# A change to a kernel

A Trainium2 kernel in Tile for eight cores. Each change is traced through the code before it is run; then its result is given, and at the end why.

## The inputs

From the reference program:

~~~python
kernel_name = 'mk_adj_resnorm_d2_adj_512_050c91'
_drawn_inputs = setup_float32
def setup_float32(seed: int = 0):
    np.random.seed(seed)
    _w = jnp.asarray
    def _rec_inputs():
        import jax
        import jax.numpy as jnp
        _gk = jax.random.key(0)
        x = -0.0002928 + 1 * jax.random.normal(jax.random.fold_in(_gk, 1), (3327, 512), jnp.float32)
        _a = jax.random.bernoulli(jax.random.fold_in(_gk, 2), 0.00961827, (3327, 3327))
        _af = _a.astype(jnp.float32)
        adj = _af
        return x, adj
    x, adj = _rec_inputs()
    def _L0_gnn_setup():
        import jax, jax.numpy as jnp
        import numpy as np
        N = 8192
        D = 512
        L = 2
        NEG_SLOPE = 0.01
        def _gat_layer(x, W, adj):
            proj = x @ W
            Wh, Ws = jnp.split(proj, 2, axis=-1)
            scores = Wh @ Ws.T
            a = jax.nn.softmax(scores, axis=-1) * adj
            out = a @ Wh
            out = out + x
            return jax.nn.leaky_relu(out, NEG_SLOPE)
        key = jax.random.key(0)
        k1, k2, k3 = jax.random.split(key, 3)
        inputs = jax.random.normal(k1, (N, D), dtype=jnp.float32)
        adj = jax.random.randint(k2, (N, N), 0, 2).astype(jnp.float32)
        W_stack = jax.random.normal(k3, (L, D, 2 * D), dtype=jnp.float32) * (1.0 / np.sqrt(D))
        return {'inputs': inputs, 'adj': adj, 'W_stack': W_stack}
    _L0_gnn_all = _L0_gnn_setup()
    _L0_gnn_in = {k: v for k, v in _L0_gnn_all.items() if k in ('W_stack', )}
    del _L0_gnn_all
    def _L1_gnn_setup():
        import jax, jax.numpy as jnp
        import numpy as np
        def _bin_sign(v):
            return jnp.sign(v)
        def _bin_sign_z(v):
            return jnp.maximum(jnp.sign(v), 0.0)
        key = jax.random.key(0)
        k1, k2, k3 = jax.random.split(key, 3)
        N, D_IN, D_OUT = (8192, 512, 512)
        x = jax.random.normal(k1, (N, D_IN), dtype=jnp.float32)
        support = jax.random.uniform(k2, (N, N), dtype=jnp.float32)
        weight = jax.random.normal(k3, (D_OUT, D_IN), dtype=jnp.float32)
        return {'x': x, 'support': support, 'weight': weight}
    _L1_gnn_all = _L1_gnn_setup()
    _L1_gnn_in = {k: v for k, v in _L1_gnn_all.items() if k in ('weight', )}
    del _L1_gnn_all
    return {
        "x": x,
        "adj": adj,
        "L0_gnn_W_stack": _L0_gnn_in["W_stack"],
        "L1_gnn_weight": _L1_gnn_in["weight"],
    }
def setup_float32(seed=0):
    import zlib
    import numpy as np
    out = dict(_drawn_inputs(seed))
    spreads = {}
    factors = {}
    for name, (base, spread) in spreads.items():
        noise = np.random.default_rng([zlib.crc32(name.encode()), seed]).standard_normal(out[name].shape)
        drawn = base * np.exp(spread * noise) if base else spread * noise
        out[name] = jnp.asarray(drawn.astype(out[name].dtype))
    for name, factor in factors.items():
        out[name] = (out[name] * factor).astype(out[name].dtype)
    return out
def setup_inputs():
    return {k: jnp.asarray(v).astype(jnp.bfloat16) for k, v in setup_float32(0).items()}
~~~

## The kernel

This version passes the check below. Parts that the changes do not touch are left out, as marked.

~~~python
import concourse.bass as bass
from concourse import mybir
from concourse.masks import make_identity
from concourse.kernels.custom_comms.operand import DstId, remote_transfer
from concourse.libnrt import PhysicalAddress, get_dma_mask_from_physical, logical_to_physical_core_id
BF = mybir.dt.bfloat16
F32 = mybir.dt.float32
F16 = mybir.dt.float16
ALU = mybir.AluOpType
ACTF = mybir.ActivationFunctionType
AX = mybir.AxisListType
N, D, NR, U = 3327, 512, 8, 416
NT = 26
GROUPS = [list(range(8))]
I32 = mybir.dt.int32
LO, HI = 1e-25, 1e25
PACK, MAGIC = 1024.0, 1.5 * 2.0**33
COL = ((32, 128), (160, 128), (288, 128), (0, 32))
ALL = list(mybir.ALL_ENGINES)
def first_core(arm):
    base = arm.logical - arm.logical % NR
    phys = [logical_to_physical_core_id(base + r, arm.node_id_4, trn_type="TRN2") for r in range(NR)]
    masks = [get_dma_mask_from_physical(p, phys[0]) if p != phys[0] else 0 for p in phys]
    rank = arm.logical % NR
    near = sorted((r for r in range(1, NR) if phys[r] // 4 == phys[0] // 4), key=lambda r: phys[r] // 2 != phys[0] // 2)
    across = [r for r in range(1, NR) if r not in near]
    sides = [sorted(near[:2]), across[:3], sorted(near[2:] + across[3:])]
    totals = [sum(bin(masks[r]).count("1") for r in side) for side in sides]
    return rank, PhysicalAddress.from_phys(phys[0]), masks[rank], sides, totals
def steps(ranks):
    found = []
    for r in ranks:
        if found and (len(found[-1]) == 1 or r - found[-1][-1] == found[-1][1] - found[-1][0]):
            found[-1].append(r)
        else:
            found.append([r])
    return [slice(f[0], f[-1] + 1, f[1] - f[0] if len(f) > 1 else 1) for f in found]
def input_shard_spec():
    return {}
def kernel(tc, ins, outs):
# ... lines 41 to 48 left out
    with es:
        big = es.enter_context(tc.sbuf_pool(name="big", bufs=1))
        sm = es.enter_context(tc.sbuf_pool(name="sm", bufs=1))
        wk = es.enter_context(tc.sbuf_pool(name="wk", bufs=3))
        psS = es.enter_context(tc.psum_pool(name="psS", bufs=5))
        psT = es.enter_context(tc.psum_pool(name="psT", bufs=3))
        def after(a, b):
            tc.add_manual_dep(
                a.ins, b.ins.name, mybir.DependencyInfo(mybir.DependencyClass.NoSync, mybir.DependencyReason.DATA),
                reason="order on one engine",
            )
        warm = wk.tile([128, 512], BF, tag="sq", bufs=1, name="warm")
        nc.vector.memset(warm[:], 0.0)
        cold = psS.tile([128, 512], F32, tag="acc", name="acc")
        for _ in range(8):
            nc.tensor.matmul(cold[:], lhsT=warm[:, 0:128], rhs=warm[:], start=True, stop=True)
        ident = sm.tile([128, 128], BF, name="ident")
        make_identity(nc, ident[:])
        identf = sm.tile([128, 128], F32, name="identf")
        make_identity(nc, identf[:])
        ones = sm.tile([128, 128], F32, name="ones")
        nc.vector.memset(ones[:], 1.0)
        epst = sm.tile([128, 1], F32, name="epst")
        nc.vector.memset(epst[:], 1e-5)
        onesb = sm.tile([128, 128], BF, name="onesb")
        nc.vector.memset(onesb[:], 1.0)
        padm = sm.tile([128, 1], F32, name="padm")
# ... lines 76 to 80 left out
        hb = sm.tile([128, 4, D], F32, name="hb")
        xo = sm.tile([128, 4, D], BF, name="xo")
        adjr = big.tile([128, 4 * 3328], BF, tag="G", name="adjr")
        adjv = adjr[:].rearrange("p (q j) -> p q j", q=4)
# ... lines 85 to 91 left out
        for l in range(2):
            wt = sm.tile([128, 4, (2 - l) * D], BF, name=f"W{l}")
# ... lines 94 to 98 left out
        def load_adj(c):
            c0, c1 = 832 * c, min(832 * c + 832, N)
            ld(
                out=adjv[:, 0:3, c0:c1],
                in_=adj[bass.ds(row0, 384), c0:c1].rearrange("(q p) c -> p q c", p=128),
            )
        trigger = []
        def ld(**kw):
            d = nc.sync.dma_start(**kw)
            for t in trigger:
                tc.add_manual_dep(
                    d.ins, t, mybir.DependencyInfo(mybir.DependencyClass.Sync, mybir.DependencyReason.DATA),
                    reason="load queued behind the exchange",
                )
        xN = big.tile([128, NT, D], BF, tag="xN", name="xN")
        nc.gpsimd.memset(xN[96:128, 25, :], 0.0)
        wown = sm.tile([128, 2, D], BF, tag="wown", name="wown")
        nc.gpsimd.memset(wown[64:128, 1, :], 0.0)
        WB = sm.tile([128, 8, 4, 2, 64], BF, name="WB")
        def evac(i, o, a):
            if i % 2:
                nc.scalar.copy(o, a)
            else:
                nc.vector.tensor_copy(o, a)
        def transpose_sq(dst, src4):
            for c in range(4):
                pt = psT.tile([128, 512], BF, tag="tp", name="pt")
                for r in range(4):
                    nc.tensor.transpose(pt[:, 128 * r : 128 * r + 128], src4(r, c), ident[:])
                evac(c, dst[:, c, :], pt[:])
        def split(t):
            return (
                t[:, 0:1152].rearrange("p (k i) -> p k i", k=4),
                t[:, 1152:1664].rearrange("p (k i) -> p k i", k=4),
            )
        x0T = sm.tile([128, 4 * U], BF, name="x0T")
# ... lines 135 to 138 left out
        for c in range(4):
            pool, tag = (psT, "tp") if c < 3 else (psS, "acc")
            pt = pool.tile([128, 512], BF, tag=tag, name="pt")
# ... lines 142 to 147 left out
            )
        def gviews(G):
            return (
                G[:, 0:9216].rearrange("p (r k i) -> p r k i", r=8, k=4),
                G[:, 9216:13312].rearrange("p (r k i) -> p r k i", r=8, k=4),
            )
        G0 = big.tile([128, 4 * 3328], BF, tag="xT", name="G0")
        pieces0 = [
            (i0, n, own, G0[:, 32 * i0 : 32 * i0 + 32 * n].rearrange("p (r k i) -> p r k i", r=8, k=4))
            for i0, n, own in x0P
        ]
        with tc.collective(replica_groups=GROUPS, shared_outs=[G0[:]], sems=3) as cc:
# ... lines 160 to 167 left out
            for j, (_, _, _, every) in enumerate(pieces0):
                cc.wait_inc(cc.sems[j], incs[j], acquire=[every])
        ld(out=adjv[0:31, 3, 0:N], in_=adj[bass.ds(row0 + 384, 31), :])
        ld(out=adjv[31:32, 3, 0:N], in_=adj[bass.ds(rowlast, 1), :])
# ... lines 172 to 194 left out
        ROWS = (32, 160, 288)
        def at(pieces, c0):
            return [(every, c0 - i0) for i0, n, _, every in pieces if i0 <= c0 < i0 + n][0]
        def make_S(pieces):
            GL = sm.tile([128, 2, 4, 128], BF, tag="GL", name="GL")
            first = pieces[0][3]
            for t in range(2):
                nc.gpsimd.tensor_copy(
                    GL[:, t, :, :].rearrange("p k (r u) -> p k r u", u=16),
                    first[:, :, :, 16 * t : 16 * t + 16].rearrange("p r k u -> p k r u"),
                )
            def S_lhs(tt, k):
                if tt < 24:
                    every, o = at(pieces, ROWS[tt // 8])
                    return every[:, tt % 8, k, o : o + 128]
                return GL[:, tt - 24, k, :]
            return S_lhs
        WsT = sm.tile([128, 4, D], BF, tag="WsT0", name="WsT")
        adjT = big.tile([128, NT, U], BF, name="adjT")
        PmT = big.tile([128, NT, U], BF, name="PmT")
        adjL = sm.tile([128, 4, 2, 128], BF, name="adjL")
# ... lines 216 to 220 left out
        def adj_src(tt, q):
            if tt >= 24:
                return adjL[:, q, tt - 24, :]
            c = U * (tt % 8) + (0, 128, 256)[tt // 8]
            return adjv[:, q, c : c + 128]
        def load_adjT(tt):
            pt = psT.tile([128, 2, 512], BF, tag="tp", name="pt")
            for u in range(2):
                for q, (i0, m) in enumerate(COL):
                    nc.tensor.transpose(pt[:, u, i0 : i0 + m], adj_src(tt + u, q), ident[:, 0:m])
            nc.scalar.copy(adjT[:, tt : tt + 2, :], pt[:, :, 0:U])
        HALF = [(0, 288), (288, 128)]
        QH = ((0, 1, 3), (2,))
        PAIRS = (0, 2, 4, 6, 8, 10, 12, 14, 24, 16, 18, 20, 22)
        def layer(l, pieces, S_lhs, xNt, adj_plan, finish, mid, ahead=None):
            def of_own(dst, wt, half_way=None):
                for e in range(4):
                    if e == 2 and half_way:
                        half_way()
                    ps = psS.tile([128, 512], F32, tag="acc", name="acc")
                    for k in range(4):
                        for i0, n, own, _ in pieces:
                            nc.tensor.matmul(
                                ps[:, i0 : i0 + n], lhsT=wt[:, k, 128 * e : 128 * e + 128], rhs=own[:, k, :],
                                start=(k == 0 and i0 == 0), stop=(k == 3), skip_group_check=True,
                            )
                    evac(e, dst[:, e, :], ps[:, 0:U])
            YT = wk.tile([128, 4, U], BF, tag="YT", bufs=1, name="YT")
            if l == 0:
                QT = wk.tile([128, 4, U], BF, tag="QT", bufs=1, name="QT")
                of_own(QT, Wt[0], lambda: transpose_sq(WsT, lambda r, c: Wt[0][:, r, D + 128 * c : D + 128 * c + 128]))
                for e in range(4):
                    ps = psS.tile([128, 512], F32, tag="acc", name="acc")
# ... lines 254 to 261 left out
            den = wk.tile([128, U], F32, tag="den", bufs=1, name="den")
            denb = wk.tile([128, U], BF, tag="denb", bufs=1, name="denb")
            negc = wk.tile([128, 2], F32, tag="negc", bufs=1, name="negc")
            masked = []
            def mask(t0):
                nc.vector.tensor_tensor(PmT[:, t0 : t0 + 2, :], PmT[:, t0 : t0 + 2, :], adjT[:, t0 : t0 + 2, :], ALU.mult)
                masked.extend((t0, t0 + 1))
            made, built = set(), set(range(0, NT, 2)) if not adj_plan else set()
            def build(t0):
                load_adjT(t0)
                built.add(t0)
                if t0 in made:
                    mask(t0)
            for t0 in adj_plan.get(-1, ()):
                build(t0)
            for i, t0 in enumerate(PAIRS):
                for tt in (t0, t0 + 1):
                    ps = psS.tile([128, 512], F32, tag="acc", name="acc")
                    for k in range(4):
                        nc.tensor.matmul(ps[:, 0:U], lhsT=S_lhs(tt, k), rhs=YT[:, k, :], start=(k == 0), stop=(k == 3))
                    if tt == 0:
                        m1 = wk.tile([128, 1], F32, tag="m1", name="m1")
                        nc.vector.tensor_reduce(out=m1[:], in_=ps[:, 0:U], axis=AX.X, op=ALU.max)
                        pm = psT.tile([128, 512], F32, tag="tp", name="pt")
                        nc.tensor.transpose(pm[0:1, 0:128], m1[:], identf[:])
                        m2 = wk.tile([1, 1], F32, tag="m2", name="m2")
                        nc.vector.tensor_reduce(out=m2[:], in_=pm[0:1, 0:128], axis=AX.X, op=ALU.max)
                        pm2 = psT.tile([128, 512], F32, tag="tp", name="pt")
# ... lines 290 to 295 left out
                Ps2 = wk.tile([128, 2, U], BF, tag="Ps", bufs=3, name="Ps")
# ... lines 297 to 311 left out
            rden = wk.tile([128, U], F32, tag="rden", bufs=1, name="rden")
            def normalizer():
                pd = psT.tile([128, 512], F32, tag="tp", name="pt")
                nc.tensor.matmul(pd[:, 0:U], lhsT=onesb[:], rhs=denb[:], start=True, stop=True)
                nc.vector.reciprocal(rden[:], pd[:, 0:U])
            fl = wk.tile([1, U], BF, tag="fl", bufs=1, name="fl")
            fl2 = wk.tile([1, U], BF, tag="sq", bufs=1, name="fl2")
            bad = wk.tile([1, 1], I32, tag="bad", bufs=1, name="bad")
            okm = wk.tile([1, 1], F32, tag="okm", bufs=1, name="okm")
            def check_den():
                nc.gpsimd.tensor_scalar(fl[:], rden[0:1, :], LO, None, ALU.is_ge)
                nc.gpsimd.tensor_scalar(fl2[:], rden[0:1, :], HI, None, ALU.is_le)
                nc.gpsimd.tensor_tensor(fl[:], fl[:], fl2[:], ALU.mult)
                nc.vector.tensor_reduce(out=okm[:], in_=fl[:], axis=AX.X, op=ALU.min)
                nc.vector.tensor_scalar(bad[:], okm[:], 0.5, None, ALU.is_lt)
            def pv(h, PxT, norm=False):
                i0, n = HALF[h]
                for k in range(4):
                    if norm and k == 2:
                        tc.mark_branch_hint_location(f"redo{l}", "LikelyTaken")
                    ps = psS.tile([128, 512], F32, tag="acc", name="acc")
                    for j, tt in enumerate(masked):
                        nc.tensor.matmul(
                            ps[:, 0:n], lhsT=xNt[:, tt, 128 * k : 128 * k + 128], rhs=PmT[:, tt, i0 : i0 + n],
                            start=(j == 0), stop=(j == NT - 1),
                        )
                    if norm and k == 0:
                        normalizer()
                        check_den()
                    if norm and k == 1:
                        mid()
                        if ahead:
                            ahead[1]()
                    nc.vector.tensor_tensor(PxT[:, k, 0:n], ps[:, 0:n], rden[:, i0 : i0 + n], ALU.mult)
            PxA = wk.tile([128, 4, 288], BF, tag="PxT", bufs=2, name="PxT")
            pv(0, PxA, True)
            flag = nc.values_load(bad[0:1, 0:1], engines=ALL)
            with tc.If(flag != 0, label=f"redo{l}"):
                mx = wk.tile([128, 8], F32, tag="mx", bufs=1, name="mx")
                mB = hb[:, 0, 0:U]
                nc.vector.memset(hb[:, 1, :], 0.0)
                with tc.For_i(0, U, 104) as c0:
                    with tc.For_i(0, 8, 1) as r:
                        ps = psT.tile([128, 512], F32, tag="tp", name="pt")
                        for k in range(4):
                            for i0, n, _, every in pieces:
                                nc.tensor.matmul(
                                    ps[0:104, i0 : i0 + n], lhsT=YT[:, k, bass.ds(c0, 104)], rhs=every[:, bass.ds(r, 1), k, :],
                                    start=(k == 0 and i0 == 0), stop=(k == 3), skip_group_check=True,
                                )
                        nc.vector.tensor_reduce(out=mx[0:104, bass.ds(r, 1)], in_=ps[0:104, 0:U], axis=AX.X, op=ALU.max)
                    mq = wk.tile([128, 1], F32, tag="mq", bufs=1, name="mq")
                    nc.vector.tensor_reduce(out=mq[0:104, :], in_=mx[0:104, :], axis=AX.X, op=ALU.max)
                    nc.vector.tensor_scalar(hb[0:104, 1, 0:104], identf[0:104, 0:104], mq[0:104, :], None, ALU.mult)
                    pb = psT.tile([128, 512], F32, tag="tp", name="pt")
                    nc.tensor.matmul(pb[:, 0:104], lhsT=ones[0:104, :], rhs=hb[0:104, 1, 0:104], start=True, stop=True)
                    nc.vector.tensor_copy(hb[:, 0, bass.ds(c0, 104)], pb[:, 0:104])
                nc.vector.memset(den[:], 0.0)
                def again(lhs, t, slot, pad=False):
                    ps = psT.tile([128, 512], F32, tag="tp", name="pt")
                    for k in range(4):
                        nc.tensor.matmul(ps[:, 0:U], lhsT=lhs(k), rhs=YT[:, k, :], start=(k == 0), stop=(k == 3))
                    sh = hb[:, 2 + slot, 0:U]
                    nc.vector.tensor_tensor(sh, ps[:, 0:U], mB, ALU.subtract)
                    if pad:
                        nc.vector.tensor_scalar(sh, sh, padm[:], None, ALU.add)
                    nc.scalar.activation(PmT[:, t, :], sh, ACTF.Exp)
                    nc.vector.tensor_tensor(den[:], den[:], PmT[:, t, :], ALU.add)
                    nc.vector.tensor_tensor(PmT[:, t, :], PmT[:, t, :], adjT[:, t, :], ALU.mult)
                with tc.For_i(0, 8, 1) as r:
                    for u in range(3):
                        every, o = at(pieces, ROWS[u])
# ... lines 384 to 389 left out
                with tc.For_i(0, 4, 1) as k:
                    ps = psT.tile([128, 512], F32, tag="tp", name="pt")
                    def one(lhsT, rhs, **kw):
                        nc.tensor.matmul(ps[:, 0:n], lhsT=lhsT, rhs=rhs, skip_group_check=True, **kw)
                    one(xNt[:, 0, bass.ds(128 * k, 128)], PmT[:, 0, i0 : i0 + n], start=True, stop=False)
                    with tc.For_i(1, NT - 1, 1) as tt:
                        one(
                            xNt[:, bass.ds(tt, 1), bass.ds(128 * k, 128)], PmT[:, bass.ds(tt, 1), i0 : i0 + n],
                            start=False, stop=False,
                        )
                    one(xNt[:, NT - 1, bass.ds(128 * k, 128)], PmT[:, NT - 1, i0 : i0 + n], start=False, stop=True)
                    nc.vector.tensor_tensor(hb[:, 2, 0:n], ps[:, 0:n], rden[:, i0 : i0 + n], ALU.mult)
                    nc.scalar.copy(PxA[:, bass.ds(k, 1), 0:n], hb[:, 2, 0:n])
            finish(0, HALF[0][0], HALF[0][1], PxA)
            PxB = wk.tile([128, 4, 288], BF, tag="PxT", bufs=2, name="PxT")
            pv(1, PxB)
            finish(1, HALF[1][0], HALF[1][1], PxB)
        x1T = sm.tile([128, 4 * U], BF, name="x1T")
        x1TA, x1TB = split(x1T)
        x1N = sm.tile([128, 4, D], BF, tag="x1N", name="x1N")
        x1NL = x1N[0:32, 3, :]
        def fin0(h, i0, n, PxT):
            dst = (x1TA, x1TB)[h]
            for e in range(4):
                ps = psS.tile([128, 512], F32, tag="acc", name="acc")
                for k in range(4):
                    nc.tensor.matmul(
                        ps[:, 0:n], lhsT=Wt[0][:, k, 128 * e : 128 * e + 128], rhs=PxT[:, k, 0:n],
                        start=(k == 0), stop=(k == 3),
                    )
                t = wk.tile([128, 288], F32, tag="t0", bufs=2, name="t0")
                for p0, np, own in x0P[:2] if h == 0 else x0P[2:]:
                    ts = slice(p0 - i0, p0 - i0 + np)
                    nc.vector.tensor_tensor(t[:, ts], ps[:, ts], own[:, e, :], ALU.add)
                nc.vector.scalar_tensor_tensor(dst[:, e, :], t[:, 0:n], 0.01, t[:, 0:n], ALU.mult, ALU.max)
            for q in QH[h]:
                c0 = COL[q][0] - i0
                pt = psT.tile([128, 512], BF, tag="tp", name="pt")
                for e in range(4):
                    nc.tensor.transpose(pt[:, 128 * e : 128 * e + 128], dst[:, e, c0 : c0 + 128], ident[:])
                evac(q, x1N[:, q, :], pt[:])
        nonbin = sm.tile([128, 13], F32, name="nonbin")
        deg = sm.tile([128, 4], F32, name="deg")
        adjw = sm.tile([128, 2], F32, name="adjw")
        bad2 = sm.tile([1, 1], I32, name="bad2")
        def binary(t0):
            junk = wk.tile([128, 2, U], BF, tag="Ps", bufs=3, name="junk")
            a = adjT[:, t0 : t0 + 2, :]
            nc.vector.scalar_tensor_tensor(
                junk[:], a, 0.0, a, ALU.not_equal, ALU.not_equal, accum_out=nonbin[:, t0 // 2 : t0 // 2 + 1]
            )
        def adj_test():
            for q in range(4):
                nc.scalar.activation(adjv[:, q, :], adjv[:, q, :], ACTF.Copy, accum_out=deg[:, q : q + 1])
            for t0 in range(0, 10, 2):
                binary(t0)
        def adj_flag():
            nc.vector.tensor_reduce(out=adjw[:, 0:1], in_=deg[:], axis=AX.X, op=ALU.max)
            nc.vector.tensor_reduce(out=adjw[:, 1:2], in_=nonbin[:], axis=AX.X, op=ALU.add)
            nc.vector.scalar_tensor_tensor(adjw[:, 0:1], adjw[:, 0:1], 255.5, adjw[:, 1:2], ALU.is_gt, ALU.add)
            pw = psT.tile([128, 512], F32, tag="tp", name="pt")
            nc.tensor.matmul(pw[:, 0:1], lhsT=ones[:], rhs=adjw[:, 0:1], start=True, stop=True)
            nc.vector.tensor_scalar(bad2[:], pw[0:1, 0:1], 0.5, None, ALU.is_gt)
        prod = []
        def share_weights():
            nc.scalar.activation(wown[64:128, 0, :], wown[64:128, 0, :], ACTF.Sign)
            nc.scalar.mul(wown[64:128, 0, 256:512], wown[64:128, 0, 256:512], 1.0 / PACK)
            wT = sm.tile([128, 2, D], BF, name="wT")
            for j in range(2):
                pt = psT.tile([128, 512], BF, tag="tp", name="pt")
                for c in range(4):
                    nc.tensor.transpose(
                        pt[:, 128 * c : 128 * c + 128], wown[:, j, 128 * c : 128 * c + 128], ident[:]
                    )
                nc.vector.tensor_copy(wT[:, j, :], pt[:])
            with tc.collective(replica_groups=GROUPS, shared_outs=[WB[:]], sems=1) as cc:
                i0 = cc.remote_dma_broadcast_einops(
                    WB[:].rearrange("p r k j d -> p r (k j d)"), wT[:, 0, :], remote_sem=cc.sems[0], repeat="R p f -> S p R f"
                )
                cc.wait_inc(cc.sems[0], i0, acquire=[WB[:]])
            prod.append(wT)
        def share_product():
            wT = prod.pop()
            ps = psT.tile([128, 512], F32, tag="tp", name="pt")
            for k in range(4):
                nc.tensor.matmul(
                    ps[:].rearrange("p (r d) -> p r d", r=8), lhsT=wT[:, 1, 128 * k : 128 * k + 128],
                    rhs=WB[:, :, k, 0, :],
                    start=(k == 0), stop=(k == 3),
                )
            mine = sm.tile([64, D], BF, tag="wown", name="mine")
            nc.vector.tensor_copy(mine[:], ps[0:64, :])
            A1 = sm.tile([128, 4, D], BF, tag="WsT0", name="A1")
            with tc.collective(replica_groups=GROUPS, shared_outs=[A1[:]], sems=1) as cc:
                i0 = cc.remote_dma_broadcast_einops(
                    A1[:], mine[:], remote_sem=cc.sems[0], repeat="R (t p) c -> S (R p) t c", sizes={"t": 4}
                )
                cc.wait_inc(cc.sems[0], i0, acquire=[A1[:]])
            prod.append(A1)
        layer(
            0, pieces0, make_S(pieces0),
            xN,
            {4: (0, 8), 5: (16, 2), 6: (10, 18), 7: (4, 12), 8: (20, 6), 9: (14, 22), 10: (24,)}, fin0, adj_test, (share_weights, share_product),
        )
        G = big.tile([128, 4 * 3328], BF, tag="G", name="G")
        GA, GB = gviews(G)
        xN1 = big.tile([128, NT, D], BF, tag="xT", name="xN1")
        NB = xN1[:, 16:24, :]
        NL = xN1[:, 24:26, :]
        with tc.collective(replica_groups=GROUPS, shared_outs=[G[:], xN1[:]], sems=5) as cc:
            s = cc.sems
            i0 = cc.remote_dma_broadcast_einops(GA, x1TA, remote_sem=s[0], repeat="R p k i -> S p R k i")
            i2 = sum(
                cc.remote_dma_broadcast_einops(
                    xN1[:, 8 * q : 8 * q + 8, :], x1N[:, q, :], remote_sem=s[2], repeat="R p c -> S p R c"
                )
                for q in range(2)
            )
            i4 = cc.remote_dma_broadcast_einops(NL, x1NL, remote_sem=s[4], repeat="R (t p) c -> S (R p) t c", sizes={"t": 2})
            i1 = cc.remote_dma_broadcast_einops(GB, x1TB, remote_sem=s[1], repeat="R p k i -> S p R k i")
            i3 = cc.remote_dma_broadcast_einops(NB, x1N[:, 2, :], remote_sem=s[3], repeat="R p c -> S p R c")
            cc.wait_inc(s[0], i0, acquire=[GA])
            cc.wait_inc(s[1], i1, acquire=[GB])
            cc.wait_inc(s[2], i2, acquire=[xN1[:, 0:16, :]])
            cc.wait_inc(s[3], i3, acquire=[NB])
            cc.wait_inc(s[4], i4, acquire=[NL])
        mean = sm.tile([128, 4], F32, name="mean")
        ba = sm.tile([128, 3, 256], F16, name="ba")
        baL = sm.tile([32, 256], F16, name="baL")
        held = []
        def fin1(h, i0, n, PxT):
            if h == 0:
                early = wk.tile([128, 4], F32, tag="w1", name="early")
                nc.scalar.activation(early[:, 0:1], epst[:], ACTF.Abs_reciprocal_sqrt)
            for q in QH[h]:
                c0, m = COL[q][0] - i0, COL[q][1]
                if h == 0:
                    ps = psS.tile([128, 512], F32, tag="acc", name="acc")
                    pieces = [(ps, 0, D)]
                    zs = [ps[0:m, 256 * c : 256 * c + 256] for c in range(2)]
                else:
                    pieces = [(psT.tile([128, 512], F32, tag="tp", name="pt"), 256 * c, 256) for c in range(2)]
                    zs = [p[0][0:m, 0:256] for p in pieces]
                last = None
                aside = q in (1, 3)
                for ps, f0, nf in pieces:
                    if not aside:
                        first = nc.tensor.matmul(
                            ps[:, 0:nf], lhsT=ident[:], rhs=x1N[:, q, f0 : f0 + nf], start=True, stop=False
                        )
                        if last is not None:
                            after(first, last)
                    for k in range(4):
                        last = nc.tensor.matmul(
                            ps[:, 0:nf], lhsT=PxT[:, k, c0 : c0 + 128], rhs=Wt[1][:, k, f0 : f0 + nf],
                            start=(k == 0 and aside), stop=(k == 3),
                        )
                if aside:
                    for c in range(2):
                        cs = slice(256 * c, 256 * c + 256)
                        nc.vector.tensor_tensor(hb[0:m, q, cs], zs[c], x1N[0:m, q, cs], ALU.add)
                    zs = [hb[0:m, q, 256 * c : 256 * c + 256] for c in range(2)]
                r = wk.tile([128, D], F32, tag="t1", bufs=2, name="t1")
                sumz = wk.tile([128, 2], F32, tag="sumz", name="sumz")
                for c in range(2):
                    cs = slice(256 * c, 256 * c + 256)
                    nc.scalar.activation(r[0:m, cs], zs[c], ACTF.Relu, scale=0.99)
                    nc.vector.scalar_tensor_tensor(r[0:m, cs], zs[c], 0.01, r[0:m, cs], ALU.mult, ALU.add)
                    nc.vector.scalar_tensor_tensor(
                        hb[0:m, q, cs], r[0:m, cs], 1.0, xo[0:m, q, cs], ALU.mult, ALU.add,
                        accum_out=sumz[0:m, c : c + 1],
                    )
                mq = mean[0:m, q : q + 1]
                nc.vector.tensor_scalar(mq, sumz[0:m, 0:1], sumz[0:m, 1:2], 1.0 / D, ALU.add, ALU.mult)
                bo = ba[:, q, :] if q < 3 else baL[:]
                hi = wk.tile([128, 288], F32, tag="t0", bufs=2, name="hi")
                nc.vector.tensor_scalar(hi[0:m, 0:256], hb[0:m, q, 256:512], mq, PACK, ALU.is_gt, ALU.mult)
                nc.vector.scalar_tensor_tensor(bo, hb[0:m, q, 0:256], mq, hi[0:m, 0:256], ALU.is_gt, ALU.add)
                def norm(q=q, m=m, mq=mq):
                    w1 = wk.tile([128, 4], F32, tag="w1", name="w1")
                    var, rs, nmr = (w1[0:m, j : j + 1] for j in range(3))
                    sq = wk.tile([128, D], BF, tag="sq", bufs=1, name="sq")
                    nc.scalar.activation(sq[0:m, :], hb[0:m, q, :], ACTF.Square, bias=mq, scale=-1.0, accum_out=var)
                    nc.scalar.activation(rs, var, ACTF.Abs_reciprocal_sqrt, bias=epst[0:m, :], scale=1.0 / D)
                    nc.vector.scalar_tensor_tensor(nmr, mq, -1.0, rs, ALU.mult, ALU.mult)
                    nc.scalar.activation(hb[0:m, q, :], hb[0:m, q, :], ACTF.Identity, bias=nmr, scale=rs)
                if q == 3:
                    held.append(norm)
                else:
                    norm()
            if h == 1:
                held.pop()()
        pieces1 = [(0, 288, x1TA, GA), (288, 128, x1TB, GB)]
        layer(1, pieces1, make_S(pieces1), xN1, {}, fin1, adj_flag)
        baN = big.tile([128, NT, 256], F16, tag="xN", name="baN")
        corr = wk.tile([128, 4, U], BF, tag="QT", bufs=1, name="corr")
        with tc.collective(replica_groups=GROUPS, shared_outs=[baN[:]], sems=3) as cc:
            s = cc.sems
            i0 = sum(
                cc.remote_dma_broadcast_einops(
                    baN[:, 8 * q : 8 * q + 8, :], ba[:, q, :], remote_sem=s[0], repeat="R p c -> S p R c"
                )
                for q in range(2)
            )
            i2 = cc.remote_dma_broadcast_einops(
                baN[:, 24:26, :], baL[:], remote_sem=s[2], repeat="R (t p) c -> S (R p) t c", sizes={"t": 2}
            )
            i1 = cc.remote_dma_broadcast_einops(baN[:, 16:24, :], ba[:, 2, :], remote_sem=s[1], repeat="R p c -> S p R c")
            cc.wait_inc(s[0], i0, acquire=[baN[:, 0:16, :]])
            cc.wait_inc(s[2], i2, acquire=[baN[:, 24:26, :]])
            cc.wait_inc(s[1], i1, acquire=[baN[:, 16:24, :]])
        ob = sm.tile([128, 4, D], BF, tag="x1N", name="ob")
        O = big.tile([128, 4 * 3328], BF, tag="G", name="O")
        Ov = [O[:, 4096 * c : 4096 * c + 4096].rearrange("p (r c) -> p r c", r=8) for c in range(3)]
        Lt = big.tile([128, 4 * 3328], BF, tag="xT", name="Lt")
        OL = Lt[0:32, 0:4096].rearrange("p (r c) -> p r c", r=8)
        outr = out[U - 1 : N, :].rearrange("(r u) c -> u r c", u=U)
        outl = out[0 : 7 * U, :].rearrange("(r u) c -> u r c", u=U)
        ORD = [t for p in PAIRS for t in (p, p + 1)]
        def banks():
            return [psS.tile([128, 512], F32, tag="acc", name="acc") for _ in range(2)]
        AL, B = ORD[:18], ORD[18:]
        def count(acc, i0, n, ks, part):
            ends = [None, None]
            for k in ks:
                for tt in part:
                    ends[0 if tt == part[0] and k == ks[0] else 1] = nc.tensor.matmul(
                        acc[k][:, 0:n], lhsT=baN[:, tt, 128 * k : 128 * k + 128], rhs=adjT[:, tt, i0 : i0 + n],
                        start=(tt == ORD[0]), stop=(tt == ORD[-1]),
                    )
            return ends
        def unpack(c, acc, i0, n):
            cT = PmT[:].rearrange("p t u -> p (t u)")[:, 640 * c : 640 * c + 640].rearrange("p (k i) -> p k i", k=4)
            for k in range(2):
                nc.vector.tensor_scalar(cT[:, 2 + k, 0:n], acc[k][:, 0:n], MAGIC, MAGIC, ALU.add, ALU.subtract)
                nc.vector.tensor_tensor(cT[:, k, 0:n], acc[k][:, 0:n], cT[:, 2 + k, 0:n], ALU.subtract)
            return cT
        def any_counts():
            flag2 = nc.values_load(bad2[0:1, 0:1], engines=ALL)
            with tc.If(flag2 != 0, label="recount"):
                for half in range(2):
                    acc = [psT.tile([128, 512], F32, tag="tp", name="pt") for _ in range(2)]
                    def part_of(at, **kw):
                        un = wk.tile([128, 256], BF, tag="t0", bufs=2, name="un")
                        if half == 0:
                            big1 = wk.tile([128, 256], F32, tag="t1", bufs=2, name="big1")
                            nc.vector.tensor_scalar(big1[:], baN[:, at, :], PACK, PACK, ALU.is_ge, ALU.mult)
                            nc.vector.tensor_tensor(un[:], baN[:, at, :], big1[:], ALU.subtract)
                        else:
                            nc.vector.tensor_scalar(un[:], baN[:, at, :], PACK, None, ALU.is_ge)
                        for k in range(2):
                            nc.tensor.matmul(
                                acc[k][:, 0:U], lhsT=un[:, 128 * k : 128 * k + 128], rhs=adjT[:, at, :],
                                skip_group_check=True, **kw,
                            )
                    part_of(0, start=True, stop=False)
                    with tc.For_i(1, NT - 1, 1) as tt:
                        part_of(bass.ds(tt, 1), start=False, stop=False)
                    part_of(NT - 1, start=False, stop=True)
                    for k in range(2):
                        nc.vector.tensor_scalar(corr[:, 2 * half + k, :], acc[k][:, 0:U], PACK if half else 1.0, None, ALU.mult)
                for q, (c0, m) in enumerate(COL):
                    pz = psT.tile([128, 512], F32, tag="tp", name="pt")
                    for k in range(4):
                        nc.tensor.matmul(
                            pz[0:m, :].rearrange("p (r e) -> p r e", r=8), lhsT=corr[:, k, c0 : c0 + m], rhs=WB[:, :, k, 1, :], start=(k == 0), stop=(k == 3)
                        )
                    nc.vector.scalar_tensor_tensor(hb[0:m, q, :], pz[0:m, :], 0.0, hb[0:m, q, :], ALU.max, ALU.add)
                nc.scalar.mul(WB[:, :, :, 1, :], WB[:, :, :, 1, :], 0.0)
        before, last_mm = [], []
        def emit(cT, i0, qs):
            for q in qs:
                c0, m = COL[q][0] - i0, COL[q][1]
                y = wk.tile([128, D], F32, tag="t1", bufs=2, name="y")
                v = wk.tile([128, 12], F32, tag="v", name="v")
                s0, s1, a0, a1, nm0, negm, c0n, dm, nvar, rs = (v[0:m, j : j + 1] for j in range(10))
                cut = 224 if q == 1 else 352
                yc = wk.tile([128, 288], F32, tag="t0", bufs=2, name="yc")
                sq = wk.tile([128, D], BF, tag="sq", bufs=1, name="sq")
                pz = [psT.tile([128, 512], F32, tag="tp", name="pt") for _ in range(2)]
                halves = ((0, 1),) if q == 2 else ((0,), (1,))
                for k, h in [(k, h) for hs in halves for ks in ((0, 2), (3,), (1,)) for h in hs for k in ks]:
                    mm = nc.tensor.matmul(
                        pz[h][:, 0:256].rearrange("p (r e) -> p r e", r=4), lhsT=cT[:, k, c0 : c0 + 128],
                        rhs=WB[:, 4 * h : 4 * h + 4, k, 1, :],
                        start=(k == 0), stop=(k == 1),
                    )
# ... lines 677 to 679 left out
                for h in range(2):
                    cs = slice(256 * h, 256 * h + 256)
                    ps = pz[h]
                    add = nc.vector.scalar_tensor_tensor(
                        y[0:m, cs], ps[0:m, 0:256], 0.0, hb[0:m, q, cs], ALU.max, ALU.add, accum_out=(s0, s1)[h]
                    )
                    if before:
                        after(add, before[h])
                    if h == 0:
                        nc.vector.tensor_scalar(nm0, s0, -2.0 / D, None, ALU.mult)
                    square = nc.scalar.activation(
                        sq[0:m, cs], y[0:m, cs], ACTF.Square, bias=nm0, accum_out=(a0, a1)[h]
                    )
                    if before and h == 0:
                        after(square, before[2])
                nc.vector.tensor_scalar(negm, s0, s1, -1.0 / D, ALU.add, ALU.mult)
                nc.vector.tensor_scalar(c0n, a0, -1.0 / D, -1e-5, ALU.mult, ALU.add)
                nc.vector.tensor_tensor(dm, negm, nm0, ALU.subtract)
                i_var = nc.vector.scalar_tensor_tensor(nvar, dm, dm, c0n, ALU.mult, ALU.add)
                after(nc.vector.tensor_scalar(yc[0:m, cut - 224 : 288], y[0:m, cut:512], negm, None, ALU.add), i_var)
                nc.scalar.activation(rs, a1, ACTF.Abs_reciprocal_sqrt, bias=nvar, scale=-1.0 / D)
                i_dve = nc.vector.tensor_scalar(ob[0:m, q, 0:cut], y[0:m, 0:cut], negm, rs, ALU.add, ALU.mult)
                i_act = nc.scalar.activation(ob[0:m, q, cut:512], yc[0:m, cut - 224 : 288], ACTF.Copy, scale=rs)
                before[:] = [i_var, i_dve, i_act]
        with tc.collective(replica_groups=GROUPS, shared_outs=[O[:], Lt[:]], sems=10) as cc:
            s = cc.sems
            CH = ((0, 160), (160, 128), (288, 128))
            acc0 = banks()
            count(acc0, *CH[0], (0, 1), AL)
            any_counts()
            acc1 = banks()
            count(acc1, *CH[1], (0, 1), AL)
            done0 = count(acc0, *CH[0], (0, 1), B)
            for q in range(4):
                if q == 0:
                    cT0 = unpack(0, acc0, *CH[0])
                    count(acc1, *CH[1], (0, 1), B)
                    emit(cT0, 0, (0,))
                elif q == 1:
                    emit(unpack(1, acc1, *CH[1]), CH[1][0], (1,))
                elif q == 2:
                    acc2 = banks()
                    after(count(acc2, *CH[2], (0, 1), ORD)[0], done0[1])
                    emit(unpack(2, acc2, *CH[2]), CH[2][0], (2,))
                else:
                    emit(cT0, 0, (3,))
                qs = (q,)
                for q in qs:
                    m, dst = (128, Ov[q]) if q < 3 else (32, OL)
                    for arm in tc.SwitchCoreId([mybir.EngineType.Pool], n=512):
                        rank, to, mask, sides, _ = first_core(arm)
                        if rank == 0:
                            cc.wait_entry_barrier(synchronizes=[dst])
                            continue
                        cc.remote_dma_fused([
                            remote_transfer(
                                dst_ids=[DstId(rid=to.rid, pnc=to.pnc)], dma_engine_mask=mask,
                                remote_sem=s[3 * q + [rank in side for side in sides].index(True) if q < 3 else 9].sem, src=ob[0:m, q, :], dst=dst[:, rank, :],
                            )
                        ])
            for arm in tc.SwitchCoreId([mybir.EngineType.Pool, mybir.EngineType.SP], n=512):
# ... lines 741 to 743 left out
                def own(o):
                    n = (128, 128, 128, 32)[o]
                    nc.sync.dma_start(out=out[128 * o : 128 * o + n, :], in_=ob[0:n, o, :])
                def others(q, g):
                    m, dst, r0 = (128, 128, 128, 32)[q], (*Ov, OL)[q], 128 * q
                    ranks, total = (sides[g], totals[g]) if q < 3 else (list(range(1, NR)), sum(totals))
                    cc.wait_inc(s[3 * q + g], total, acquire=[dst[:, r, :] for r in ranks])
                    for r in steps(ranks) if q < 3 else ():
                        rows = outr[1 + r0 : 1 + r0 + m, slice(r.start - 1, r.stop - 1, r.step)]
                        nc.sync.dma_start(out=rows, in_=dst[:, r, :])
                    if q == 3:
                        nc.sync.dma_start(out=outl[r0 : r0 + m, 1:7], in_=dst[:, 1:7, :])
                        nc.sync.dma_start(out=out[b7 + r0 : N, :], in_=dst[0 : N - b7 - r0, 7, :])
                own(0)
                others(0, 0)
# ... lines 759 to 771 left out
~~~

## The check

Each version is built for the chip and then run in the instruction-level simulator with its race detector on. The run must end, and the outputs must be finite and agree with the reference within bounds. A version can fail by a data race, a semaphore race, a deadlock, NaN or inf, wrong values, a read of memory that it has not written, or a refusal by the build. The simulator fills memory that was never written with NaN and refuses most reads of bytes that still belong to an earlier tile. Tile gives a tile its slot at its first write; tiles of one tag take their slots in the order in which the code first writes them, while other ready work may be reordered; a deadlock over slots is found when the kernel is built.

## Change 1, to the kernel above

~~~diff
--- before.py
+++ after.py
@@ -518,6 +518,102 @@
         baL = sm.tile([32, 256], F16, name="baL")
         held = []
         def fin1(h, i0, n, PxT):
+            for q in QH[h]:
+                c0 = COL[q][0] - i0
+                pt = psT.tile([128, 512], BF, tag="tp", name="pt")
+                for e in range(4):
+                    nc.tensor.transpose(pt[:, 128 * e : 128 * e + 128], dst[:, e, c0 : c0 + 128], ident[:])
+                evac(q, x1N[:, q, :], pt[:])
+        nonbin = sm.tile([128, 13], F32, name="nonbin")
+        deg = sm.tile([128, 4], F32, name="deg")
+        adjw = sm.tile([128, 2], F32, name="adjw")
+        bad2 = sm.tile([1, 1], I32, name="bad2")
+        def binary(t0):
+            junk = wk.tile([128, 2, U], BF, tag="Ps", bufs=3, name="junk")
+            a = adjT[:, t0 : t0 + 2, :]
+            nc.vector.scalar_tensor_tensor(
+                junk[:], a, 0.0, a, ALU.not_equal, ALU.not_equal, accum_out=nonbin[:, t0 // 2 : t0 // 2 + 1]
+            )
+        def adj_test():
+            for q in range(4):
+                nc.scalar.activation(adjv[:, q, :], adjv[:, q, :], ACTF.Copy, accum_out=deg[:, q : q + 1])
+            for t0 in range(0, 10, 2):
+                binary(t0)
+        def adj_flag():
+            nc.vector.tensor_reduce(out=adjw[:, 0:1], in_=deg[:], axis=AX.X, op=ALU.max)
+            nc.vector.tensor_reduce(out=adjw[:, 1:2], in_=nonbin[:], axis=AX.X, op=ALU.add)
+            nc.vector.scalar_tensor_tensor(adjw[:, 0:1], adjw[:, 0:1], 255.5, adjw[:, 1:2], ALU.is_gt, ALU.add)
+            pw = psT.tile([128, 512], F32, tag="tp", name="pt")
+            nc.tensor.matmul(pw[:, 0:1], lhsT=ones[:], rhs=adjw[:, 0:1], start=True, stop=True)
+            nc.vector.tensor_scalar(bad2[:], pw[0:1, 0:1], 0.5, None, ALU.is_gt)
+        prod = []
+        def share_weights():
+            nc.scalar.activation(wown[64:128, 0, :], wown[64:128, 0, :], ACTF.Sign)
+            nc.scalar.mul(wown[64:128, 0, 256:512], wown[64:128, 0, 256:512], 1.0 / PACK)
+            wT = sm.tile([128, 2, D], BF, name="wT")
+            for j in range(2):
+                pt = psT.tile([128, 512], BF, tag="tp", name="pt")
+                for c in range(4):
+                    nc.tensor.transpose(
+                        pt[:, 128 * c : 128 * c + 128], wown[:, j, 128 * c : 128 * c + 128], ident[:]
+                    )
+                nc.vector.tensor_copy(wT[:, j, :], pt[:])
+            with tc.collective(replica_groups=GROUPS, shared_outs=[WB[:]], sems=1) as cc:
+                i0 = cc.remote_dma_broadcast_einops(
+                    WB[:].rearrange("p r k j d -> p r (k j d)"), wT[:, 0, :], remote_sem=cc.sems[0], repeat="R p f -> S p R f"
+                )
+                cc.wait_inc(cc.sems[0], i0, acquire=[WB[:]])
+            prod.append(wT)
+        def share_product():
+            wT = prod.pop()
+            ps = psT.tile([128, 512], F32, tag="tp", name="pt")
+            for k in range(4):
+                nc.tensor.matmul(
+                    ps[:].rearrange("p (r d) -> p r d", r=8), lhsT=wT[:, 1, 128 * k : 128 * k + 128],
+                    rhs=WB[:, :, k, 0, :],
+                    start=(k == 0), stop=(k == 3),
+                )
+            mine = sm.tile([64, D], BF, tag="wown", name="mine")
+            nc.vector.tensor_copy(mine[:], ps[0:64, :])
+            A1 = sm.tile([128, 4, D], BF, tag="WsT0", name="A1")
+            with tc.collective(replica_groups=GROUPS, shared_outs=[A1[:]], sems=1) as cc:
+                i0 = cc.remote_dma_broadcast_einops(
+                    A1[:], mine[:], remote_sem=cc.sems[0], repeat="R (t p) c -> S (R p) t c", sizes={"t": 4}
+                )
+                cc.wait_inc(cc.sems[0], i0, acquire=[A1[:]])
+            prod.append(A1)
+        layer(
+            0, pieces0, make_S(pieces0),
+            xN,
+            {4: (0, 8), 5: (16, 2), 6: (10, 18), 7: (4, 12), 8: (20, 6), 9: (14, 22), 10: (24,)}, fin0, adj_test, (share_weights, share_product),
+        )
+        G = big.tile([128, 4 * 3328], BF, tag="G", name="G")
+        GA, GB = gviews(G)
+        xN1 = big.tile([128, NT, D], BF, tag="xT", name="xN1")
+        NB = xN1[:, 16:24, :]
+        NL = xN1[:, 24:26, :]
+        with tc.collective(replica_groups=GROUPS, shared_outs=[G[:], xN1[:]], sems=5) as cc:
+            s = cc.sems
+            i0 = cc.remote_dma_broadcast_einops(GA, x1TA, remote_sem=s[0], repeat="R p k i -> S p R k i")
+            i2 = sum(
+                cc.remote_dma_broadcast_einops(
+                    xN1[:, 8 * q : 8 * q + 8, :], x1N[:, q, :], remote_sem=s[2], repeat="R p c -> S p R c"
+                )
+                for q in range(2)
+            )
+            i4 = cc.remote_dma_broadcast_einops(NL, x1NL, remote_sem=s[4], repeat="R (t p) c -> S (R p) t c", sizes={"t": 2})
+            i1 = cc.remote_dma_broadcast_einops(GB, x1TB, remote_sem=s[1], repeat="R p k i -> S p R k i")
+            i3 = cc.remote_dma_broadcast_einops(NB, x1N[:, 2, :], remote_sem=s[3], repeat="R p c -> S p R c")
+            cc.wait_inc(s[0], i0, acquire=[GA])
+            cc.wait_inc(s[1], i1, acquire=[GB])
+            cc.wait_inc(s[2], i2, acquire=[xN1[:, 0:16, :]])
+            cc.wait_inc(s[3], i3, acquire=[NB])
+            cc.wait_inc(s[4], i4, acquire=[NL])
+        mean = sm.tile([128, 4], F32, name="mean")
+        ba = sm.tile([128, 3, 256], F16, name="ba")
+        baL = sm.tile([32, 256], F16, name="baL")
+        held = []
+        def fin1(h, i0, n, PxT):
             if h == 0:
                 early = wk.tile([128, 4], F32, tag="w1", name="early")
                 nc.scalar.activation(early[:, 0:1], epst[:], ACTF.Abs_reciprocal_sqrt)
@@ -608,7 +704,7 @@
         ORD = [t for p in PAIRS for t in (p, p + 1)]
         def banks():
             return [psS.tile([128, 512], F32, tag="acc", name="acc") for _ in range(2)]
-        AL, B = ORD[:18], ORD[18:]
+        A, L, B = ORD[:16], ORD[16:18], ORD[18:]
         def count(acc, i0, n, ks, part):
             ends = [None, None]
             for k in ks:
@@ -705,10 +801,12 @@
             s = cc.sems
             CH = ((0, 160), (160, 128), (288, 128))
             acc0 = banks()
-            count(acc0, *CH[0], (0, 1), AL)
+            count(acc0, *CH[0], (0, 1), A)
+            acc1 = banks()
+            count(acc1, *CH[1], (0, 1), A)
+            count(acc0, *CH[0], (0, 1), L)
             any_counts()
-            acc1 = banks()
-            count(acc1, *CH[1], (0, 1), AL)
+            count(acc1, *CH[1], (0, 1), L)
             done0 = count(acc0, *CH[0], (0, 1), B)
             for q in range(4):
                 if q == 0:
~~~

### Trace

1. The diff, hunk by hunk.
 - Hunk 1 puts 96 lines between `def fin1(h, i0, n, PxT):` and its old body. The first `fin1` now gets the tail of `fin0` as its body. After it come second copies of `nonbin`, `deg`, `adjw`, `bad2`, `binary`, `adj_test`, `adj_flag`, `prod`, `share_weights`, `share_product`, a second `layer(0, ...)` call, a second five-semaphore collective into `G` and `xN1`, second `mean`, `ba`, `baL`, `held`, and then the real `fin1`. Tags touched include "G", "xT", "wown", "WsT0", "GL", "wT", and all the work and PSUM tags of a layer.
 - Hunk 2 replaces `AL, B` by `A, L, B = ORD[:16], ORD[16:18], ORD[18:]`.
 - Hunk 3 counts A into `acc0`, then A into `acc1`, then L into `acc0`, then runs `any_counts()`, then L into `acc1`. PSUM tag "acc".

2. The first `fin1`. Its body names `dst`, which it does not assign itself. Does that raise an error? Python resolves the name only when the function is called. The second `def fin1(h, i0, n, PxT):` rebinds the name before `layer(1, pieces1, make_S(pieces1), xN1, {}, fin1, adj_flag)`. The stub is never called, so it does no harm.

3. The statements after it sit at the level of `def fin1`, not inside it: `nonbin = sm.tile(...)` has the indentation of the `def`. They execute. So layer 0 is emitted once by the old code, followed by the first `G`/`xN1` exchange, and is then emitted again with the same inputs `pieces0`, `xN` and the same `adj_plan`. `fin0` is the old one and is still bound.

4. Which tiles does the second layer 0 read?
 - `make_S(pieces0)` reads `first = pieces0[0][3]`, a view of `G0`. `every[:, tt % 8, k, o : o + 128]` in `S_lhs` is `G0` too. `G0` is `big.tile(..., tag="xT", name="G0")` with one buffer.
 - `load_adjT` reads `adjv[:, q, c : c + 128]`, a view of `adjr`, tag "G", one buffer. `adj_test` reads and rewrites `adjv`.
 - `share_weights` applies Sign to `wown[64:128, 0, :]` and transposes `wown`. That tile has tag "wown", one buffer.
 - `transpose_sq(WsT, ...)` writes `WsT` and the layer presumably reads it in the left-out lines. It has tag "WsT0", one buffer.

5. Who takes those slots between the two layers? In the first layer 0, at `norm and k == 1` of `pv(0)`, `share_product` runs `mine = sm.tile([64, D], BF, tag="wown", name="mine")` and copies into it. Then `A1 = sm.tile(..., tag="WsT0", ...)` is filled by a collective. After the layer, `G` (tag "G") and `xN1` (tag "xT") are filled by the exchange. In the code before the change all old owners were finished by then. Now all four have accesses later in the program.

6. A slot is freed by a release that depends on all accessors of its tile. Take "wown" with one slot.
 - `nc.vector.tensor_copy(mine[:], ps[0:64, :])` of the first pass needs the slot.
 - The slot is held by `wown` until its last accessor, which is now the transpose in the second `share_weights`.
 - That transpose is emitted in the second `pv(0, PxA, True)`. This lies after the first pass's `flag = nc.values_load(bad[0:1, 0:1], engines=ALL)` and `with tc.If(flag != 0, label=f"redo{l}")`.

7. Could the scheduler simply run the second `share_weights` before the first `mine` copy? Within straight-line code other ready work may be reordered, so a late reader alone does not prove a cycle. Here a branch on all engines stands between them: the redo If is a discrete unit, and its body is not interleaved with the instructions outside. The copy is traced before that branch and the reader after it. If code keeps its side of the branch, the copy waits on something behind the branch, and the branch never comes.

8. The same question for "xT" and "G", one slot each. The first exchange writes `xN1` and needs `G0` released. `G0`'s last accessors include the matmuls in the second `redo0` If body, `rhs=every[:, bass.ds(r, 1), k, :]`, behind the second If. The first exchange writes `G` and needs `adjr` released, whose last accessor is the second `adj_test` or `load_adjT`. The first exchange stands before the second layer, with its semaphores, and the second layer itself opens two collectives (WB and A1) in the middle of `pv(0)`. For the exchange to get its slot it would have to sink below these and below a control-flow block. That is a second crossing of the same kind.

9. Could this instead end as a stale read of `G0` after `xN1` has landed? That would need the slot handed over before the last reader. The release depends on every accessor, so the handover waits. The failure takes the form of waiting, not of a foreign read.

10. Would the values have been right otherwise? Layer 0's inputs are mostly unchanged. `Sign` is idempotent, but `nc.scalar.mul(wown[64:128, 0, 256:512], ..., 1.0 / PACK)` follows a fresh Sign, so the result is the same. `adj_test` copies `adjv` onto itself. Values do not come first.

11. The label `redo0` and the hint location of that name are now made twice. Whether the builder refuses a repeated label is not shown, so the verdict does not rest on it.

12. Hunks 2 and 3. `ORD[16:18]` is (24, 25), since `PAIRS[8]` is 24. For `acc0`: A starts at tt = 0 with `start=(tt == ORD[0])`, L adds 24 and 25, and B ends at `ORD[-1]` = 23 with stop. For `acc1` the tiles and the order are the same. Each k has its own bank, so one start does not clear another group's bits, which is the PSUM page's rule for open groups.

13. Banks in hunk 3: `acc0` takes 2 and `acc1` takes 2 of the 5 "acc" slots, all held across `any_counts`. That function uses only "tp": 2 for `acc` and then 1 for `pz`, out of 3. `acc2 = banks()` needs two slots: one is free and the other comes back after `unpack(0, acc0, ...)`. `done0` still comes from the B count. The split closes without a fault.

14. Weighing. The regrouped counts are sound. The duplicated layer is the fault: `mine`, `A1`, `G` and `xN1` of the first pass need one-buffer slots whose owners `wown`, `WsT`, `G0` and `adjr` are accessed again in the second pass, beyond If blocks on all engines. The forecast is a deadlock over slots found when the kernel is built. A refusal over the repeated label is the weaker alternative.

Verdict before the run: it deadlocks (chance of passing: 3 in 100).

### Result

The version deadlocked.

~~~text
concourse.bass_interp.DeadlockException: Deadlock detected!
Tile GL_1246 (needed by I-1247, InstTensorCopy from kernel.py::202) is waiting for a slot of tag 'GL' (without tag= or offset=, a tile's tag is its name) of pool 'sm' (bufs=1); all of that tag's slots are held by GL_241.
Tile A1_810 (needed by I-811, InstRemoteDMABroadcastHostgenTriggerAnt from kernel.py::483) is waiting for a slot of tag 'WsT0' of pool 'sm' (bufs=1); all of that tag's slots are held by WsT_229.
Tile mine_808 (needed by I-809, InstTensorCopy from kernel.py::481) is waiting for a slot of tag 'wown' of pool 'sm' (bufs=1); all of that tag's slots are held by wown_159.
Tile pt_906 (needed by I-879, BassTileConditionalBlock from kernel.py::349) is waiting for a slot of tag 'tp' of pool 'psT' (bufs=3); only 1 of that tag's slots is held (by pt_803), but this control-flow block can't start until as many are free as its body uses.
If the tiles on a line above must be live at the same time, raise bufs= for their tag or give some of them another tag.
Core 0, ins I-813, InstRemoteDMABroadcastHostgenTriggerAnt from kernel.py::484 deadlocked waiting for instruction I-811, InstRemoteDMABroadcastHostgenTriggerAnt from kernel.py::483 to complete in instruction I-813
Core 0, ins I-813, InstRemoteDMABroadcastHostgenTriggerAnt from kernel.py::484 deadlocked waiting for instruction I-809, InstTensorCopy from kernel.py::481 to complete in instruction I-813
Core 0, ins I-814, InstRemoteWaitInc from kernel.py::487 deadlocked waiting for instruction I-813, InstRemoteDMABroadcastHostgenTriggerAnt from kernel.py::484 to complete in instruction I-814
Core 0, ins I-814, InstRemoteWaitInc from kernel.py::487 deadlocked waiting for instruction I-811, InstRemoteDMABroadcastHostgenTriggerAnt from kernel.py::483 to start in instruction I-814
Core 0, ins I-1020, InstMatmult from kernel.py::416 deadlocked waiting for instruction I-1018, InstTensorCopy from kernel.py::402 to complete in instruction I-1020
[cut]
~~~

## Trying a fix

Steps 5 and 6 found it: `mine_808` waits for tag 'wown' held by `wown_159`, `A1_810` for 'WsT0' held by `WsT_229`, because the inserted second `layer(0, ...)` reuses the old owners. The repair must remove that duplicated block; the regrouped counts stay. The message is cut.

~~~diff
--- before.py
+++ after.py
@@ -519,100 +519,4 @@
         held = []
         def fin1(h, i0, n, PxT):
-            for q in QH[h]:
-                c0 = COL[q][0] - i0
-                pt = psT.tile([128, 512], BF, tag="tp", name="pt")
-                for e in range(4):
-                    nc.tensor.transpose(pt[:, 128 * e : 128 * e + 128], dst[:, e, c0 : c0 + 128], ident[:])
-                evac(q, x1N[:, q, :], pt[:])
-        nonbin = sm.tile([128, 13], F32, name="nonbin")
-        deg = sm.tile([128, 4], F32, name="deg")
-        adjw = sm.tile([128, 2], F32, name="adjw")
-        bad2 = sm.tile([1, 1], I32, name="bad2")
-        def binary(t0):
-            junk = wk.tile([128, 2, U], BF, tag="Ps", bufs=3, name="junk")
-            a = adjT[:, t0 : t0 + 2, :]
-            nc.vector.scalar_tensor_tensor(
-                junk[:], a, 0.0, a, ALU.not_equal, ALU.not_equal, accum_out=nonbin[:, t0 // 2 : t0 // 2 + 1]
-            )
-        def adj_test():
-            for q in range(4):
-                nc.scalar.activation(adjv[:, q, :], adjv[:, q, :], ACTF.Copy, accum_out=deg[:, q : q + 1])
-            for t0 in range(0, 10, 2):
-                binary(t0)
-        def adj_flag():
-            nc.vector.tensor_reduce(out=adjw[:, 0:1], in_=deg[:], axis=AX.X, op=ALU.max)
-            nc.vector.tensor_reduce(out=adjw[:, 1:2], in_=nonbin[:], axis=AX.X, op=ALU.add)
-            nc.vector.scalar_tensor_tensor(adjw[:, 0:1], adjw[:, 0:1], 255.5, adjw[:, 1:2], ALU.is_gt, ALU.add)
-            pw = psT.tile([128, 512], F32, tag="tp", name="pt")
-            nc.tensor.matmul(pw[:, 0:1], lhsT=ones[:], rhs=adjw[:, 0:1], start=True, stop=True)
-            nc.vector.tensor_scalar(bad2[:], pw[0:1, 0:1], 0.5, None, ALU.is_gt)
-        prod = []
-        def share_weights():
-            nc.scalar.activation(wown[64:128, 0, :], wown[64:128, 0, :], ACTF.Sign)
-            nc.scalar.mul(wown[64:128, 0, 256:512], wown[64:128, 0, 256:512], 1.0 / PACK)
-            wT = sm.tile([128, 2, D], BF, name="wT")
-            for j in range(2):
-                pt = psT.tile([128, 512], BF, tag="tp", name="pt")
-                for c in range(4):
-                    nc.tensor.transpose(
-                        pt[:, 128 * c : 128 * c + 128], wown[:, j, 128 * c : 128 * c + 128], ident[:]
-                    )
-                nc.vector.tensor_copy(wT[:, j, :], pt[:])
-            with tc.collective(replica_groups=GROUPS, shared_outs=[WB[:]], sems=1) as cc:
-                i0 = cc.remote_dma_broadcast_einops(
-                    WB[:].rearrange("p r k j d -> p r (k j d)"), wT[:, 0, :], remote_sem=cc.sems[0], repeat="R p f -> S p R f"
-                )
-                cc.wait_inc(cc.sems[0], i0, acquire=[WB[:]])
-            prod.append(wT)
-        def share_product():
-            wT = prod.pop()
-            ps = psT.tile([128, 512], F32, tag="tp", name="pt")
-            for k in range(4):
-                nc.tensor.matmul(
-                    ps[:].rearrange("p (r d) -> p r d", r=8), lhsT=wT[:, 1, 128 * k : 128 * k + 128],
-                    rhs=WB[:, :, k, 0, :],
-                    start=(k == 0), stop=(k == 3),
-                )
-            mine = sm.tile([64, D], BF, tag="wown", name="mine")
-            nc.vector.tensor_copy(mine[:], ps[0:64, :])
-            A1 = sm.tile([128, 4, D], BF, tag="WsT0", name="A1")
-            with tc.collective(replica_groups=GROUPS, shared_outs=[A1[:]], sems=1) as cc:
-                i0 = cc.remote_dma_broadcast_einops(
-                    A1[:], mine[:], remote_sem=cc.sems[0], repeat="R (t p) c -> S (R p) t c", sizes={"t": 4}
-                )
-                cc.wait_inc(cc.sems[0], i0, acquire=[A1[:]])
-            prod.append(A1)
-        layer(
-            0, pieces0, make_S(pieces0),
-            xN,
-            {4: (0, 8), 5: (16, 2), 6: (10, 18), 7: (4, 12), 8: (20, 6), 9: (14, 22), 10: (24,)}, fin0, adj_test, (share_weights, share_product),
-        )
-        G = big.tile([128, 4 * 3328], BF, tag="G", name="G")
-        GA, GB = gviews(G)
-        xN1 = big.tile([128, NT, D], BF, tag="xT", name="xN1")
-        NB = xN1[:, 16:24, :]
-        NL = xN1[:, 24:26, :]
-        with tc.collective(replica_groups=GROUPS, shared_outs=[G[:], xN1[:]], sems=5) as cc:
-            s = cc.sems
-            i0 = cc.remote_dma_broadcast_einops(GA, x1TA, remote_sem=s[0], repeat="R p k i -> S p R k i")
-            i2 = sum(
-                cc.remote_dma_broadcast_einops(
-                    xN1[:, 8 * q : 8 * q + 8, :], x1N[:, q, :], remote_sem=s[2], repeat="R p c -> S p R c"
-                )
-                for q in range(2)
-            )
-            i4 = cc.remote_dma_broadcast_einops(NL, x1NL, remote_sem=s[4], repeat="R (t p) c -> S (R p) t c", sizes={"t": 2})
-            i1 = cc.remote_dma_broadcast_einops(GB, x1TB, remote_sem=s[1], repeat="R p k i -> S p R k i")
-            i3 = cc.remote_dma_broadcast_einops(NB, x1N[:, 2, :], remote_sem=s[3], repeat="R p c -> S p R c")
-            cc.wait_inc(s[0], i0, acquire=[GA])
-            cc.wait_inc(s[1], i1, acquire=[GB])
-            cc.wait_inc(s[2], i2, acquire=[xN1[:, 0:16, :]])
-            cc.wait_inc(s[3], i3, acquire=[NB])
-            cc.wait_inc(s[4], i4, acquire=[NL])
-        mean = sm.tile([128, 4], F32, name="mean")
-        ba = sm.tile([128, 3, 256], F16, name="ba")
-        baL = sm.tile([32, 256], F16, name="baL")
-        held = []
-        def fin1(h, i0, n, PxT):
             if h == 0:
                 early = wk.tile([128, 4], F32, tag="w1", name="early")
~~~

With the second layer 0 and its exchange gone, `wown`, `WsT`, `G0` and `adjr` have their last uses before the later owners of their tags. The split counts remain. `acc0` and `acc1` hold four of five 'acc' slots across `any_counts`, whose body uses only 'tp'; `acc2` gets the fifth slot and one that `unpack` of `acc0` frees. Start and stop flags still meet the first and last tile. The remaining risk is a fault hidden so far in those counts, which looks small. Chance of passing: 93 in 100.

The patched version passed the check.

The run confirms that removing the second layer 0 ends the deadlock and that the split counts pass with it; the patched version was not run on a chip. The patch cures the fault, adds no order, and gives up the whole of hunk 1 while keeping hunks 2 and 3. The forecast's "whose body uses only 'tp'" holds for PSUM alone: the body of `any_counts` also takes "t0" and "t1" from `wk`.

## Why change 1 failed

The deciding rule, from the message, is that a tile cannot get a slot while all of its tag's slots are held, and that a control-flow block cannot start until its body's slots are free. Before the change, each one-buffer slot's old owner had its last access before the block or the new owner's first write, so nothing before a block waited for a slot whose owner was used behind that block. After it, the copy into `mine` stands before the first redo block and waits for `wown`, which the second layer uses behind that block.

On a chip. The build stops while the instructions are being ordered, so no program exists and nothing reaches a chip.

The trace in hindsight. The forecast was right, and steps 5 to 7 decided it.

Step 4 overlooked that "GL" also has one slot and is taken again by the second `make_S`, though step 1 lists the tag; the message names it.

Step 8's waits of `G` and `xN1` for `adjr` and `G0` follow the same pattern, but the printed part of the message does not show them. Step 7 named the branch as the obstacle; the message adds that the block lacked "tp" slots. The one held, `pt_803`, is by its number the product tile of the first `share_product`, which the waiting copy into `mine` must read before it is released, so the cycle closes there. The doubt over the repeated label in step 11 stopped nothing before this deadlock.

Steps 12 and 13 judged the split count sound. The patched version keeps those counts and passed, which bears this out.

Step 6 is false in one detail: it places the transpose of the second `share_weights` in the second `pv(0, PxA, True)`. `pv` is printed whole and calls only `ahead[1]()`, which is `share_product`; `share_weights` is `ahead[0]`, so its call must stand in lines left out of `layer`. Step 8 repeats the slip when it puts the WB collective in the middle of `pv(0)`. The second `share_weights` still lies behind the first redo block, so the forecast is not affected.

To carry over. When a change emits a whole stage a second time, list each tag of which a new tile takes over a slot while no other is free, and check whether the repeated stage still reads or writes the old owner at a point that cannot run before the new tile's first write, as behind a control-flow block.
